# Final-tile LayerNorm tail on the Vector engine: where the centred, gamma-scaled halves are kept, and the waits around them

A Trainium2 kernel in raw Bass, reviewed for correctness before it was run.

## The reference

~~~python
import numpy as np
import jax
import jax.numpy as jnp
def _softmax(x, axis=-1):
    return jax.nn.softmax(x, axis=axis)
def _gelu(x):
    return jax.nn.gelu(x, approximate=True)
def _silu(x):
    return jax.nn.silu(x)
def _sigmoid(x):
    return jax.nn.sigmoid(x)
def _layernorm(x, axis=-1, eps=1e-05):
    m = jnp.mean(x, axis=axis, keepdims=True)
    v = jnp.var(x, axis=axis, keepdims=True)
    return (x - m) / jnp.sqrt(v + eps)
def _scatter_add(tgt, idx, src, axis=0):
    return tgt.at[idx].add(src)
def _segment_sum(src, seg, n):
    return jax.ops.segment_sum(src, seg, n)
kernel_name = 'mk_cond_seq_d1_seqx_r2_b93546'
def setup_inputs(seed: int=0):
    np.random.seed(seed)
    _w = jnp.asarray
    def _rec_inputs():
        import jax
        import jax.numpy as jnp
        _rk = jax.random.key(seed)
        x = -1.528e-05 + 0.9999 * jax.random.normal(jax.random.fold_in(_rk, 1), (8, 512, 1024), jnp.float32)
        _lenS = 512 - jax.random.randint(jax.random.fold_in(_rk, 7), (8,), 0, max(1, 512 // 4) + 1, jnp.int32)
        _lenS2 = 512 - jax.random.randint(jax.random.fold_in(_rk, 8), (8,), 0, max(1, 512 // 4) + 1, jnp.int32)
        itok_B_1_2 = jax.random.randint(jax.random.fold_in(_rk, 11), (8,), 1, 3, jnp.int32)
        return (x, itok_B_1_2)
    x, itok_B_1_2 = _rec_inputs()
    def _L0_cond_setup():
        import jax, jax.numpy as jnp
        import numpy as np
        H = 1024
        K = 512
        R = 3
        B = 8
        S = 1024
        LN_EPS = 1e-05
        key = jax.random.key(seed)
        ks = jax.random.split(key, 8)
        sd_d = 1.0 / np.sqrt(H)
        sd_u = 1.0 / np.sqrt(K)
        return {'role': jax.random.randint(ks[0], (B,), 0, R), 'hidden_states': jax.random.normal(ks[1], (B, S, H), dtype=jnp.float32), 'W_down': jax.random.uniform(ks[2], (R, H, K), jnp.float32, -sd_d, sd_d), 'b_down': jax.random.uniform(ks[3], (R, K), jnp.float32, -sd_d, sd_d), 'W_up': jax.random.uniform(ks[4], (R, K, H), jnp.float32, -sd_u, sd_u), 'b_up': jax.random.uniform(ks[5], (R, H), jnp.float32, -sd_u, sd_u), 'gamma': jnp.ones((R, H), jnp.float32), 'beta': jnp.zeros((R, H), jnp.float32)}
    _L0_cond_all = _L0_cond_setup()
    _L0_cond_in = {k: v for k, v in _L0_cond_all.items() if k in ('W_down', 'b_down', 'W_up', 'b_up', 'gamma', 'beta')}
    del _L0_cond_all
    return {'x': x, 'itok_B_1_2': itok_B_1_2, 'L0_cond_W_down': _L0_cond_in['W_down'], 'L0_cond_b_down': _L0_cond_in['b_down'], 'L0_cond_W_up': _L0_cond_in['W_up'], 'L0_cond_b_up': _L0_cond_in['b_up'], 'L0_cond_gamma': _L0_cond_in['gamma'], 'L0_cond_beta': _L0_cond_in['beta']}
def reference(x, itok_B_1_2, L0_cond_W_down, L0_cond_b_down, L0_cond_W_up, L0_cond_b_up, L0_cond_gamma, L0_cond_beta):
    import jax
    import jax.numpy as jnp
    def _L0_cond_ref(role, hidden_states, W_down, b_down, W_up, b_up, gamma, beta):
        import jax, jax.numpy as jnp
        import numpy as np
        H = 1024
        K = 512
        R = 3
        B = 8
        S = 1024
        LN_EPS = 1e-05
        h = jnp.einsum('bsh,bhk->bsk', hidden_states, W_down[role]) + b_down[role][:, None, :]
        h = jax.nn.gelu(h, approximate=False)
        u = jnp.einsum('bsk,bkh->bsh', h, W_up[role]) + b_up[role][:, None, :]
        y = hidden_states + u
        mean = jnp.mean(y, axis=-1, keepdims=True)
        var = jnp.mean(jnp.square(y - mean), axis=-1, keepdims=True)
        yn = (y - mean) * jax.lax.rsqrt(var + LN_EPS)
        return yn * gamma[role][:, None, :] + beta[role][:, None, :]
    x = _L0_cond_ref(itok_B_1_2, x, L0_cond_W_down, L0_cond_b_down, L0_cond_W_up, L0_cond_b_up, L0_cond_gamma, L0_cond_beta)
    return x
_drawn_inputs = setup_inputs
def setup_inputs(seed=0):
    import zlib
    import numpy as np
    out = dict(_drawn_inputs(seed))
    spreads = {'L0_cond_gamma': (1.0, 0.2), 'L0_cond_beta': (0.0, 0.1)}
    factors = {'L0_cond_b_down': 8.0}
    for name, (base, spread) in spreads.items():
        noise = np.random.default_rng([zlib.crc32(name.encode()), seed]).standard_normal(out[name].shape)
        drawn = base * np.exp(spread * noise) if base else spread * noise
        out[name] = jnp.asarray(drawn.astype(out[name].dtype))
    for name, factor in factors.items():
        out[name] = (out[name] * factor).astype(out[name].dtype)
    return out
~~~

## The kernel before

This version passed the check below.

~~~python
from contextlib import ExitStack
import concourse.bass as bass
from concourse import mybir
P = 128
LN_EPS = 1e-05
ALU = mybir.AluOpType
ACT = mybir.ActivationFunctionType
F32 = mybir.dt.float32
BF16 = mybir.dt.bfloat16
F32R = mybir.dt.float32r
I32 = mybir.dt.int32
def bass_role_adapter_layernorm(
    nc: bass.Bass,
    x: bass.AP,
    xT: bass.AP,
    roles: bass.AP,
    W_down: bass.AP,
    b_down_cols: bass.AP,
    W_up: bass.AP,
    b_up: bass.AP,
    gamma: bass.AP,
    beta: bass.AP,
    out: bass.AP,
):
    B, S, H = x.shape
    R, _, K = W_down.shape
    HC = H // P
    KC = K // P
    NT = S // P
    NLOAD = 4
    CPL = HC // NLOAD
    BANK = 512
    HALVES = H // BANK
    WARM_UP = 12
    assert KC == NLOAD and S == BANK and K == BANK and HALVES == 2 and NT == 4 and CPL == 2
    with ExitStack() as ctx:
        def sb(name, shape, dt):
            return ctx.enter_context(nc.sbuf_tensor(name, shape, dt))
        def sem(name):
            return ctx.enter_context(nc.semaphore(name))
        x_stage = sb("x_stage", [P, NLOAD, CPL * S], F32)
        wd_stage = sb("wd_stage", [P, NLOAD, CPL * K], F32)
        wu_stage = sb("wu_stage", [P, KC, H], F32)
        x_hi = sb("x_hi", [P, NLOAD, CPL * S], F32R)
        x_lo = sb("x_lo", [P, NLOAD, CPL * S], F32R)
        wd_hi = sb("wd_hi", [P, NLOAD, CPL * K], F32R)
        wd_lo = sb("wd_lo", [P, NLOAD, CPL * K], F32R)
        wu_hi = sb("wu_hi", [P, KC, H], F32R)
        wu_lo = sb("wu_lo", [P, KC, H], F32R)
        h_full = sb("h_full", [P, KC, S], F32)
        h_hi = sb("h_hi", [P, KC, S], F32R)
        h_lo = sb("h_lo", [P, KC, S], F32R)
        rows = sb("rows", [P, NT, H], F32)
        b_up_row = sb("b_up_row", [P, H], F32)
        gamma_row = sb("gamma_row", [P, H], F32)
        beta_row = sb("beta_row", [P, H], F32)
        b_down_all = sb("b_down_all", [P, R * KC], F32)
        roles_sb = sb("roles_sb", [1, B], I32)
        row_sum = sb("row_sum", [P, NT], F32)
        neg_mean = sb("neg_mean", [P, NT], F32)
        neg_mean_scaled = sb("neg_mean_scaled", [P, NT], F32)
        half_sums = sb("half_sums", [P, HALVES], F32)
        first_mean = sb("first_mean", [P, 2], F32)
        neg_shift = sb("neg_shift", [P, 1], F32)
        last_mean = sb("last_mean", [P, 1], F32)
        first_var_eps = sb("first_var_eps", [P, 1], F32)
        square_shift = sb("square_shift", [P, 1], F32)
        known_var = sb("known_var", [P, 1], F32)
        squares = sb("squares", [P, H], BF16)
        var = sb("var", [P, NT], F32)
        half_var = sb("half_var", [P, HALVES], F32)
        var_eps = sb("var_eps", [P, NT], F32)
        rstd = sb("rstd", [P, NT], F32)
        eps = sb("eps", [P, 1], F32)
        unused = sb("unused", [P, 1], F32)
        minus_half = sb("minus_half", [P, 1], F32)
        down_ps = ctx.enter_context(nc.psum_tensor("down_ps", [P, KC, BANK], F32))
        up_ps = ctx.enter_context(nc.psum_tensor("up_ps", [P, 2, H], F32))
        roles_landed = sem("roles_landed")
        b_down_landed = sem("b_down_landed")
        b_up_landed = sem("b_up_landed")
        gamma_landed = sem("gamma_landed")
        beta_landed = sem("beta_landed")
        x_landed = [sem(f"x_landed{i}") for i in range(NLOAD)]
        wd_landed = [sem(f"wd_landed{i}") for i in range(NLOAD)]
        first_x_landed = sem("first_x_landed")
        first_wd_landed = sem("first_wd_landed")
        wu_landed = [sem(f"wu_landed{i}") for i in range(KC)]
        rows_landed = [sem(f"rows_landed{t}") for t in range(NT)]
        stored = [sem(f"stored{t}") for t in range(NT)]
        last_stored = sem("last_stored")
        x_hi_ready = sem("x_hi_ready")
        wd_hi_ready = sem("wd_hi_ready")
        first_x_hi = sem("first_x_hi")
        first_wd_hi = sem("first_wd_hi")
        wu_hi_ready = sem("wu_hi_ready")
        h_full_ready = sem("h_full_ready")
        h_hi_ready = sem("h_hi_ready")
        x_split = sem("x_split")
        wd_split = sem("wd_split")
        wu_split = sem("wu_split")
        h_split = sem("h_split")
        d_part_used = sem("d_part_used")
        down_ready = sem("down_ready")
        up_ready = sem("up_ready")
        last_half_ready = sem("last_half_ready")
        biased = sem("biased")
        summed = sem("summed")
        last_half_summed = sem("last_half_summed")
        first_mean_ready = sem("first_mean_ready")
        shift_ready = sem("shift_ready")
        last_mean_ready = sem("last_mean_ready")
        square_shift_ready = sem("square_shift_ready")
        known_var_ready = sem("known_var_ready")
        scaled_mean_ready = sem("scaled_mean_ready")
        mean_ready = sem("mean_ready")
        var_ready = sem("var_ready")
        half_var_ready = sem("half_var_ready")
        first_var_eps_ready = sem("first_var_eps_ready")
        zeros_ready = sem("zeros_ready")
        constants_ready = sem("constants_ready")
        var_eps_ready = sem("var_eps_ready")
        rstd_ready = sem("rstd_ready")
        scaled = sem("scaled")
        normed = sem("normed")
        def load_role(eng, batch):
            return eng.value_load(roles_sb[0:1, bass.ds(batch, 1)], min_val=0, max_val=R - 1)
        last_tile = up_ps[:, (NT - 1) % 2, :]
        PIECES = (slice(0, BANK), slice(BANK, BANK + BANK // 2), slice(BANK + BANK // 2, H))
        centred = h_full[:, :, :].rearrange("p (t i) s -> p t (i s)", t=2)
        def is_first(batch):
            return isinstance(batch, int) and batch == 0
        def is_last(batch):
            return isinstance(batch, int) and batch == B - 1
        block = ctx.enter_context(nc.Block())
        @block.sync
        def _(sp):
            def x_src(batch):
                return xT[batch].rearrange("(p n c) s -> p n (c s)", n=NLOAD, c=CPL)
            def wd_src(role):
                return W_down[role].rearrange("(p n c) k -> p n (c k)", n=NLOAD, c=CPL)
            def load_x_part(batch, i):
                sp.dma_start(x_stage[:, i, :], x_src(batch)[:, i, :]).then_inc(x_landed[i], 16)
            def load_wd_part(role, i):
                sp.dma_start(wd_stage[:, i, :], wd_src(role)[:, i, :]).then_inc(wd_landed[i], 16)
            def load_ahead(batch, role, i):
                sp.wait_ge(x_split, NLOAD * (batch - 1) + i + 1)
                load_x_part(batch, i)
                sp.wait_ge(wd_split, NLOAD * (batch - 1) + i + 1)
                load_wd_part(role, i)
            def load_wu_part(role, i):
                sp.dma_start(wu_stage[:, i, :], W_up[role, i * P:(i + 1) * P, :]).then_inc(wu_landed[i], 16)
            def load_rows(b, t):
                if not is_first(b):
                    sp.wait_ge(stored[t], 16 * b)
                sp.dma_start(rows[:, t, :], x[b, t * P:(t + 1) * P, :]).then_inc(rows_landed[t], 16)
            def load_role_row(row, param, role, landed):
                sp.dma_start(row[:, :], param[bass.ds(role, 1), :].partition_broadcast(P)).then_inc(landed, 16)
            def store_last(t):
                b = B - 1
                sp.wait_ge(normed, NT * b + t + 1)
                sp.dma_start(out[b, t * P:(t + 1) * P, :], rows[:, t, :]).then_inc(stored[t], 16)
            def steps(b):
                first, last = is_first(b), is_last(b)
                role = load_role(sp, b)
                load_rows(b, 0)
                load_rows(b, 1)
                if not first:
                    load_rows(b, 2)
                    sp.wait_ge(normed, NT * b)
                load_role_row(gamma_row, gamma, role, gamma_landed)
                load_role_row(beta_row, beta, role, beta_landed)
                if first:
                    load_rows(b, 2)
                load_rows(b, 3)
                if last:
                    return
                next_role = load_role(sp, b + 1)
                if first:
                    for i in range(1, NLOAD):
                        load_ahead(1, next_role, i)
                for i in range(KC):
                    sp.wait_ge(wu_split, KC * b + i + 1)
                    load_wu_part(next_role, i)
                sp.wait_ge(biased, NT * (b + 1))
                load_role_row(b_up_row, b_up, next_role, b_up_landed)
                if isinstance(b, int) and b + 2 == B:
                    return
                role_after = load_role(sp, b + 2)
                for i in range(NLOAD):
                    load_ahead(b + 2, role_after, i)
            sp.dma_start(x_stage[:, 0, 0:S], x_src(0)[:, 0, 0:S]).then_inc(first_x_landed, 16)
            sp.dma_start(x_stage[:, 0, S:CPL * S], x_src(0)[:, 0, S:CPL * S]).then_inc(x_landed[0], 16)
            sp.wait_ge(roles_landed, 16)
            first_role = load_role(sp, 0)
            sp.dma_start(wd_stage[:, 0, 0:K], wd_src(first_role)[:, 0, 0:K]).then_inc(first_wd_landed, 16)
            sp.dma_start(wd_stage[:, 0, K:CPL * K], wd_src(first_role)[:, 0, K:CPL * K]).then_inc(wd_landed[0], 16)
            for i in range(1, NLOAD):
                load_x_part(0, i)
                load_wd_part(first_role, i)
            for i in range(KC):
                load_wu_part(first_role, i)
            load_ahead(1, load_role(sp, 1), 0)
            load_role_row(b_up_row, b_up, first_role, b_up_landed)
            steps(0)
            with sp.Fori(1, B - 2) as b:
                steps(b)
            steps(B - 2)
            steps(B - 1)
            for t in range(NT - 1):
                store_last(t)
            for i, piece in enumerate(PIECES):
                sp.wait_ge(normed, NT * B + i)
                sp.dma_start(out[B - 1, (NT - 1) * P:NT * P, piece], rows[:, NT - 1, piece]).then_inc(last_stored, 16)
            for t in range(NT - 1):
                sp.wait_ge(stored[t], 16 * B)
            sp.wait_ge(stored[NT - 1], 16 * (B - 1))
            sp.wait_ge(last_stored, 16 * len(PIECES))
        @block.tensor
        def _(pe):
            PASSES = ((wd_hi, x_hi), (wd_hi, x_lo), (wd_lo, x_hi))
            def down(n, c, kc, down_pass, start=False, stop=False):
                wd_part, x_part = PASSES[down_pass]
                return pe.matmul(down_ps[:, kc, :], wd_part[:, n, c * K + kc * P:c * K + (kc + 1) * P],
                                 x_part[:, n, c * S:(c + 1) * S], start=start, stop=stop)
            def up(t, kc, halves=range(HALVES)):
                for h_part, wu_part in ((h_hi, wu_hi), (h_hi, wu_lo), (h_lo, wu_hi)):
                    for i in halves:
                        half = slice(i * BANK, (i + 1) * BANK)
                        mm = pe.matmul(up_ps[:, t % 2, half], h_part[:, kc, t * P:(t + 1) * P], wu_part[:, kc, half],
                                       start=(kc == 0 and h_part is h_hi and wu_part is wu_hi),
                                       stop=(kc == KC - 1 and h_part is h_lo))
                return mm
            def steps(b):
                first = is_first(b)
                if not first:
                    pe.wait_ge(h_split, KC * b)
                for n in range(NLOAD // 2):
                    parts = NLOAD * b + n + 1
                    chunks_apart = first and n == 0
                    for down_pass in range(len(PASSES)):
                        if down_pass == 0 and not chunks_apart:
                            pe.wait_ge(x_hi_ready, parts)
                            pe.wait_ge(wd_hi_ready, parts)
                        elif down_pass == 1:
                            pe.wait_ge(x_split, parts)
                        elif down_pass == 2:
                            pe.wait_ge(wd_split, parts)
                        for c in range(CPL):
                            if chunks_apart and down_pass == 0:
                                pe.wait_ge(*((first_x_hi, 1) if c == 0 else (x_hi_ready, 1)))
                                pe.wait_ge(*((first_wd_hi, 1) if c == 0 else (wd_hi_ready, 1)))
                            for kc in range(KC):
                                mm = down(n, c, kc, down_pass, start=(n == 0 and down_pass == 0 and c == 0))
                    mm.then_inc(d_part_used, 1)
                for kc in range(KC):
                    for n in range(NLOAD // 2, NLOAD):
                        if kc == 0:
                            pe.wait_ge(x_split, NLOAD * b + n + 1)
                            pe.wait_ge(wd_split, NLOAD * b + n + 1)
                        for c in range(CPL):
                            for down_pass in range(len(PASSES)):
                                mm = down(n, c, kc, down_pass,
                                          stop=(n == NLOAD - 1 and c == CPL - 1 and down_pass == len(PASSES) - 1))
                    mm.then_inc(down_ready, 1)
                for t in range(NT):
                    if t < 2:
                        if not first:
                            pe.wait_ge(summed, NT * b - 2 + t + 1)
                    else:
                        pe.wait_ge(summed, NT * b + t - 1)
                    if is_last(b) and t == NT - 1:
                        for i in range(HALVES):
                            for kc in range(KC):
                                mm = up(t, kc, [i])
                            mm.then_inc(last_half_ready, 1)
                        continue
                    for kc in range(KC):
                        if t == 0:
                            pe.wait_ge(wu_split, KC * b + kc + 1)
                            pe.wait_ge(h_split, KC * b + kc + 1)
                        mm = up(t, kc)
                    mm.then_inc(up_ready, 1)
            pe.wait_ge(zeros_ready, 1)
            for _ in range(WARM_UP):
                pe.matmul(up_ps[:, 0, 0:BANK], squares[:, 0:P], squares[:, 0:BANK], start=True, stop=True)
            steps(0)
            with pe.Fori(1, B - 1) as b:
                steps(b)
            steps(B - 1)
        @block.scalar
        def _(act):
            def round_x_part(batch, i):
                act.wait_ge(x_landed[i], 16 * (batch + 1))
                act.copy(x_hi[:, i, :], x_stage[:, i, :]).then_inc(x_hi_ready, 1)
            def round_wd_part(batch, i):
                act.wait_ge(wd_landed[i], 16 * (batch + 1))
                act.copy(wd_hi[:, i, :], wd_stage[:, i, :]).then_inc(wd_hi_ready, 1)
            def round_next_x(b, i):
                if i < NLOAD // 2:
                    act.wait_ge(d_part_used, (NLOAD // 2) * b + i + 1)
                else:
                    act.wait_ge(down_ready, KC * (b + 1))
                round_x_part(b + 1, i)
            def round_next_part(b, i):
                round_next_x(b, i)
                round_wd_part(b + 1, i)
            def round_wu(b, i):
                act.wait_ge(wu_landed[i], 16 * (b + 1))
                act.copy(wu_hi[:, i, :], wu_stage[:, i, :]).then_inc(wu_hi_ready, 1)
            def store(b, t):
                act.wait_ge(normed, NT * b + t + 1)
                act.dma_start(out[b, t * P:(t + 1) * P, :], rows[:, t, :]).then_inc(stored[t], 16)
            def gelu(b, kc, role):
                act.wait_ge(down_ready, KC * b + kc + 1)
                if not is_first(b):
                    act.wait_ge(normed, NT * b)
                bias = b_down_all[:, bass.ds(role * KC + kc, 1)]
                act.activation(h_full[:, kc, :], down_ps[:, kc, :], ACT.Gelu, bias=bias).then_inc(h_full_ready, 1)
                act.wait_ge(h_full_ready, KC * b + kc + 1)
                act.copy(h_hi[:, kc, :], h_full[:, kc, :]).then_inc(h_hi_ready, 1)
            def variance(b, t):
                tiles = NT * b + t + 1
                act.wait_ge(summed, tiles)
                act.mul(neg_mean_scaled[:, t:t + 1], row_sum[:, t:t + 1], -1.0 / H * H ** -0.5).then_inc(scaled_mean_ready, 1)
                act.mul(neg_mean[:, t:t + 1], row_sum[:, t:t + 1], -1.0 / H).then_inc(mean_ready, 1)
                act.wait_ge(scaled_mean_ready, tiles)
                act.activation(squares[:, :], rows[:, t, :], ACT.Square, bias=neg_mean_scaled[:, t:t + 1],
                               scale=H ** -0.5, accum_out=var[:, t:t + 1]).then_inc(var_ready, 1)
            def last_variance():
                second = slice(BANK, H)
                act.wait_ge(last_half_summed, 1)
                act.mul(first_mean[:, 0:1], half_sums[:, 0:1], -1.0 / BANK * H ** -0.5).then_inc(first_mean_ready, 1)
                act.mul(first_mean[:, 1:2], half_sums[:, 0:1], -1.0 / BANK).then_inc(first_mean_ready, 1)
                act.wait_ge(first_mean_ready, 1)
                act.activation(squares[:, 0:BANK], last_tile[:, 0:BANK], ACT.Square, bias=first_mean[:, 0:1],
                               scale=H ** -0.5, accum_out=half_var[:, 0:1]).then_inc(half_var_ready, 1)
                act.wait_ge(last_half_summed, 2)
                act.activation(squares[:, second], last_tile[:, second], ACT.Square,
                               scale=H ** -0.5, accum_out=half_var[:, 1:2]).then_inc(half_var_ready, 1)
            def first_steps():
                role = load_role(act, 0)
                for i in range(KC):
                    round_wu(0, i)
                gelu(0, 0, role)
                round_next_part(0, 0)
                gelu(0, 1, role)
                gelu(0, 2, role)
                gelu(0, 3, role)
                round_next_part(0, 1)
                variance(0, 0)
                round_next_part(0, 2)
                variance(0, 1)
                store(0, 0)
                round_next_part(0, 3)
                variance(0, 2)
                store(0, 1)
            def steps(b):
                last = is_last(b)
                role = load_role(act, b)
                act.wait_ge(up_ready, NT * b)
                round_wu(b, 0)
                variance(b - 1, NT - 1)
                store(b - 1, NT - 2)
                for i in range(1, KC):
                    round_wu(b, i)
                store(b - 1, NT - 1)
                if not last:
                    round_next_part(b, 0)
                    round_next_x(b, 1)
                gelu(b, 0, role)
                if not last:
                    round_wd_part(b + 1, 1)
                gelu(b, 1, role)
                gelu(b, 2, role)
                gelu(b, 3, role)
                if not last:
                    round_next_part(b, 2)
                    round_next_part(b, 3)
                variance(b, 0)
                variance(b, 1)
                if not last:
                    store(b, 0)
                variance(b, 2)
                if not last:
                    store(b, 1)
            act.dma_start(roles_sb[:, :], roles).then_inc(roles_landed, 16)
            act.dma_start(b_down_all[:, :], b_down_cols).then_inc(b_down_landed, 16)
            act.wait_ge(constants_ready, 2)
            act.activation(unused[:, :], eps[:, :], ACT.Gelu)
            act.wait_ge(first_x_landed, 16)
            act.copy(x_hi[:, 0, 0:S], x_stage[:, 0, 0:S]).then_inc(first_x_hi, 1)
            act.wait_ge(x_landed[0], 16)
            act.copy(x_hi[:, 0, S:CPL * S], x_stage[:, 0, S:CPL * S]).then_inc(x_hi_ready, 1)
            act.wait_ge(first_wd_landed, 16)
            act.copy(wd_hi[:, 0, 0:K], wd_stage[:, 0, 0:K]).then_inc(first_wd_hi, 1)
            act.wait_ge(wd_landed[0], 16)
            act.copy(wd_hi[:, 0, K:CPL * K], wd_stage[:, 0, K:CPL * K]).then_inc(wd_hi_ready, 1)
            for i in range(1, NLOAD):
                round_x_part(0, i)
                round_wd_part(0, i)
            act.wait_ge(roles_landed, 16)
            act.wait_ge(b_down_landed, 16)
            first_steps()
            with act.Fori(1, B - 1) as b:
                steps(b)
            steps(B - 1)
            last_variance()
        @block.gpsimd
        def _(pool):
            def inverse_deviation(b, t):
                pool.wait_ge(var_ready, NT * b + t + 1)
                pool.tensor_tensor(var_eps[:, t:t + 1], var[:, t:t + 1], eps[:, :], ALU.add).then_inc(var_eps_ready, 1)
                pool.wait_ge(var_eps_ready, NT * b + t + 1)
                pool.tensor_tensor(rstd[:, t:t + 1], var_eps[:, t:t + 1], minus_half[:, :],
                                   ALU.pow).then_inc(rstd_ready, 1)
            def last_inverse_deviation():
                t = NT - 1
                pool.wait_ge(half_var_ready, 1)
                pool.tensor_tensor(first_var_eps[:, :], half_var[:, 0:1], eps[:, :], ALU.add).then_inc(first_var_eps_ready, 1)
                pool.wait_ge(shift_ready, 1)
                pool.tensor_tensor(square_shift[:, :], neg_shift[:, :], neg_shift[:, :], ALU.mult).then_inc(square_shift_ready, 1)
                pool.wait_ge(square_shift_ready, 1)
                pool.wait_ge(first_var_eps_ready, 1)
                pool.tensor_tensor(known_var[:, :], first_var_eps[:, :], square_shift[:, :],
                                   ALU.subtract).then_inc(known_var_ready, 1)
                pool.wait_ge(known_var_ready, 1)
                pool.wait_ge(half_var_ready, 2)
                pool.tensor_tensor(var_eps[:, t:t + 1], half_var[:, 1:2], known_var[:, :], ALU.add).then_inc(var_eps_ready, 1)
                pool.wait_ge(var_eps_ready, NT * B)
                pool.tensor_tensor(rstd[:, t:t + 1], var_eps[:, t:t + 1], minus_half[:, :],
                                   ALU.pow).then_inc(rstd_ready, 1)
            pool.memset(eps[:, :], LN_EPS).then_inc(constants_ready, 1)
            pool.memset(minus_half[:, :], -0.5).then_inc(constants_ready, 1)
            pool.wait_ge(constants_ready, 2)
            with pool.Fori(0, B - 1) as b:
                for t in range(NT):
                    inverse_deviation(b, t)
            for t in range(NT - 1):
                inverse_deviation(B - 1, t)
            last_inverse_deviation()
        @block.vector
        def _(dve):
            def split_x_part(batch, i):
                dve.wait_ge(x_hi_ready, NLOAD * batch + i + 1)
                dve.tensor_tensor(x_lo[:, i, :], x_stage[:, i, :], x_hi[:, i, :].bitcast(F32),
                                  ALU.subtract).then_inc(x_split, 1)
            def split_wd_part(batch, i):
                dve.wait_ge(wd_hi_ready, NLOAD * batch + i + 1)
                dve.tensor_tensor(wd_lo[:, i, :], wd_stage[:, i, :], wd_hi[:, i, :].bitcast(F32),
                                  ALU.subtract).then_inc(wd_split, 1)
            def split_wu(b, i):
                dve.wait_ge(wu_hi_ready, KC * b + i + 1)
                dve.tensor_tensor(wu_lo[:, i, :], wu_stage[:, i, :], wu_hi[:, i, :].bitcast(F32),
                                  ALU.subtract).then_inc(wu_split, 1)
            def split_h(b, kc):
                dve.wait_ge(h_hi_ready, KC * b + kc + 1)
                dve.tensor_tensor(h_lo[:, kc, :], h_full[:, kc, :], h_hi[:, kc, :].bitcast(F32),
                                  ALU.subtract).then_inc(h_split, 1)
            def bias_tile(b, t):
                if t == 0:
                    dve.wait_ge(b_up_landed, 16 * (b + 1))
                dve.wait_ge(rows_landed[t], 16 * (b + 1))
                dve.tensor_tensor(rows[:, t, :], rows[:, t, :], b_up_row[:, :], ALU.add).then_inc(biased, 1)
            def sum_tile(b, t):
                dve.wait_ge(biased, NT * b + t + 1)
                dve.wait_ge(up_ready, NT * b + t + 1)
                dve.scalar_tensor_tensor(out=rows[:, t, :], in0=up_ps[:, t % 2, :], scalar=1.0,
                                         in1=rows[:, t, :], op0=ALU.mult, op1=ALU.add,
                                         accum_out=row_sum[:, t:t + 1]).then_inc(summed, 1)
            def sum_first_half():
                t, half = NT - 1, slice(0, BANK)
                dve.wait_ge(biased, NT * B)
                dve.wait_ge(last_half_ready, 1)
                dve.scalar_tensor_tensor(out=last_tile[:, half], in0=last_tile[:, half], scalar=1.0,
                                         in1=rows[:, t, half], op0=ALU.mult, op1=ALU.add,
                                         accum_out=half_sums[:, 0:1]).then_inc(last_half_summed, 1)
            def sum_second_half():
                t, half = NT - 1, slice(BANK, H)
                dve.wait_ge(first_mean_ready, 2)
                dve.wait_ge(last_half_ready, 2)
                dve.scalar_tensor_tensor(out=last_tile[:, half], in0=last_tile[:, half], scalar=first_mean[:, 1:2],
                                         in1=rows[:, t, half], op0=ALU.add, op1=ALU.add,
                                         accum_out=half_sums[:, 1:2]).then_inc(last_half_summed, 1)
            def last_norm():
                t = NT - 1
                dve.wait_ge(last_half_summed, 2)
                dve.tensor_scalar(neg_shift[:, :], half_sums[:, 1:2], -1.0 / H, None, ALU.mult).then_inc(shift_ready, 1)
                dve.wait_ge(shift_ready, 1)
                dve.tensor_tensor(last_mean[:, :], first_mean[:, 1:2], neg_shift[:, :],
                                  ALU.add).then_inc(last_mean_ready, 1)
                dve.wait_ge(last_mean_ready, 1)
                for i, mean in enumerate((last_mean, neg_shift)):
                    half = slice(i * BANK, (i + 1) * BANK)
                    dve.wait_ge(half_var_ready, i + 1)
                    dve.scalar_tensor_tensor(out=last_tile[:, half], in0=last_tile[:, half], scalar=mean[:, :],
                                             in1=gamma_row[:, half], op0=ALU.add, op1=ALU.mult).then_inc(scaled, 1)
                dve.wait_ge(half_var_ready, 2)
                dve.wait_ge(rstd_ready, NT * B)
                for i, piece in enumerate(PIECES):
                    dve.wait_ge(scaled, NT * B + min(i, 1))
                    dve.scalar_tensor_tensor(out=rows[:, t, piece], in0=last_tile[:, piece],
                                             scalar=rstd[:, t:t + 1], in1=beta_row[:, piece],
                                             op0=ALU.mult, op1=ALU.add).then_inc(normed, 1)
            def centre_tile(b, t):
                if t == 0:
                    dve.wait_ge(gamma_landed, 16 * (b + 1))
                dve.wait_ge(mean_ready, NT * b + t + 1)
                dve.scalar_tensor_tensor(out=centred[:, t % 2, :], in0=rows[:, t, :], scalar=neg_mean[:, t:t + 1],
                                         in1=gamma_row[:, :], op0=ALU.add, op1=ALU.mult).then_inc(scaled, 1)
            def finish_tile(b, t):
                if t == 0:
                    dve.wait_ge(beta_landed, 16 * (b + 1))
                dve.wait_ge(var_ready, NT * b + t + 1)
                dve.wait_ge(rstd_ready, NT * b + t + 1)
                dve.wait_ge(scaled, NT * b + t + 1)
                dve.scalar_tensor_tensor(out=rows[:, t, :], in0=centred[:, t % 2, :], scalar=rstd[:, t:t + 1],
                                         in1=beta_row[:, :], op0=ALU.mult, op1=ALU.add).then_inc(normed, 1)
            def first_steps():
                for i in range(KC):
                    split_wu(0, i)
                split_h(0, 0)
                split_x_part(1, 0)
                split_wd_part(1, 0)
                split_h(0, 1)
                split_h(0, 2)
                split_h(0, 3)
                for t in range(NT):
                    bias_tile(0, t)
                sum_tile(0, 0)
                split_x_part(1, 1)
                split_wd_part(1, 1)
                centre_tile(0, 0)
                finish_tile(0, 0)
                split_x_part(1, 2)
                sum_tile(0, 1)
                split_wd_part(1, 2)
                centre_tile(0, 1)
                split_x_part(1, 3)
                finish_tile(0, 1)
                sum_tile(0, 2)
                split_wd_part(1, 3)
                centre_tile(0, 2)
                finish_tile(0, 2)
            def down_steps(b):
                last = is_last(b)
                sum_tile(b - 1, NT - 1)
                split_wu(b, 0)
                centre_tile(b - 1, NT - 1)
                split_wu(b, 1)
                finish_tile(b - 1, NT - 1)
                split_wu(b, 2)
                split_wu(b, 3)
                for t in range(NT - 1):
                    bias_tile(b, t)
                if not last:
                    split_x_part(b + 1, 0)
                    split_wd_part(b + 1, 0)
                split_h(b, 0)
                if not last:
                    split_x_part(b + 1, 1)
                split_h(b, 1)
                if not last:
                    split_wd_part(b + 1, 1)
                split_h(b, 2)
                bias_tile(b, NT - 1)
                split_h(b, 3)
            def steps(b):
                down_steps(b)
                split_x_part(b + 1, 2)
                split_wd_part(b + 1, 2)
                sum_tile(b, 0)
                split_x_part(b + 1, 3)
                centre_tile(b, 0)
                split_wd_part(b + 1, 3)
                finish_tile(b, 0)
                for t in range(1, NT - 1):
                    sum_tile(b, t)
                    centre_tile(b, t)
                    finish_tile(b, t)
            def last_steps():
                b = B - 1
                down_steps(b)
                for t in range(NT - 2):
                    sum_tile(b, t)
                    centre_tile(b, t)
                    finish_tile(b, t)
                sum_tile(b, NT - 2)
                centre_tile(b, NT - 2)
                sum_first_half()
                finish_tile(b, NT - 2)
                sum_second_half()
                last_norm()
            dve.memset(squares[:, 0:BANK], 0.0).then_inc(zeros_ready, 1)
            for i in range(NLOAD):
                split_x_part(0, i)
                split_wd_part(0, i)
            first_steps()
            with dve.Fori(1, B - 1) as b:
                steps(b)
            last_steps()
def kernel(**inputs):
    import numpy as np
    import concourse.bacc as bacc
    from concourse.bass_utils import run_bass_kernel_spmd
    x = np.ascontiguousarray(inputs["x"])
    roles = np.ascontiguousarray(inputs["itok_B_1_2"])
    b_down = np.ascontiguousarray(inputs["L0_cond_b_down"])
    R, K = b_down.shape
    arrays = {
        "x": x,
        "xT": np.ascontiguousarray(x.transpose(0, 2, 1)),
        "roles": roles.reshape(1, -1),
        "W_down": np.ascontiguousarray(inputs["L0_cond_W_down"]),
        "b_down_cols": np.ascontiguousarray(b_down.reshape(R, K // P, P).transpose(2, 0, 1).reshape(P, -1)),
        "W_up": np.ascontiguousarray(inputs["L0_cond_W_up"]),
        "b_up": np.ascontiguousarray(inputs["L0_cond_b_up"]),
        "gamma": np.ascontiguousarray(inputs["L0_cond_gamma"]),
        "beta": np.ascontiguousarray(inputs["L0_cond_beta"]),
    }
    nc = bacc.Bacc("TRN2", target_bir_lowering=False, num_devices=1)
    args = [nc.dram_tensor(name, a.shape, mybir.dt.from_np(a.dtype), kind="ExternalInput").ap()
            for name, a in arrays.items()]
    out = nc.dram_tensor("out", x.shape, mybir.dt.from_np(x.dtype), kind="ExternalOutput").ap()
    bass_role_adapter_layernorm(nc, *args, out)
    result = run_bass_kernel_spmd(nc, [arrays], core_ids=[0])
    return result.results[0]["out"]
~~~

## The change

The last tile of the last batch is normalised in two 512-column halves to shorten the kernel's tail. The change writes the centred, gamma-scaled halves into the SBUF buffer `centred`, as every other tile already does, instead of back over `last_tile` in PSUM. ScalarE's Square pass still reads `last_tile` unmodified, so VectorE no longer waits for each half's variance before scaling. The final multiply-add by `rstd` and `beta` then takes all its operands from SBUF.

~~~diff
--- before.py
+++ after.py
@@ -491,16 +491,15 @@
                                   ALU.add).then_inc(last_mean_ready, 1)
                 dve.wait_ge(last_mean_ready, 1)
                 for i, mean in enumerate((last_mean, neg_shift)):
                     half = slice(i * BANK, (i + 1) * BANK)
-                    dve.wait_ge(half_var_ready, i + 1)
-                    dve.scalar_tensor_tensor(out=last_tile[:, half], in0=last_tile[:, half], scalar=mean[:, :],
+                    dve.scalar_tensor_tensor(out=centred[:, t % 2, half], in0=last_tile[:, half], scalar=mean[:, :],
                                              in1=gamma_row[:, half], op0=ALU.add, op1=ALU.mult).then_inc(scaled, 1)
                 dve.wait_ge(half_var_ready, 2)
                 dve.wait_ge(rstd_ready, NT * B)
                 for i, piece in enumerate(PIECES):
                     dve.wait_ge(scaled, NT * B + min(i, 1))
-                    dve.scalar_tensor_tensor(out=rows[:, t, piece], in0=last_tile[:, piece],
+                    dve.scalar_tensor_tensor(out=rows[:, t, piece], in0=centred[:, t % 2, piece],
                                              scalar=rstd[:, t:t + 1], in1=beta_row[:, piece],
                                              op0=ALU.mult, op1=ALU.add).then_inc(normed, 1)
             def centre_tile(b, t):
                 if t == 0:
~~~

## The check

The check is the build for the chip, then a run in the instruction-level simulator with its race detector on. The run must end, and the outputs must be finite and agree with the reference within bounds. The ways it can end:

A. it passes
B. a data race: two accesses to the same memory (SBUF, PSUM or DRAM) that nothing orders, a PSUM bank conflict among them
C. a semaphore race: a wait that different increments can meet, or an increment or clear that is not ordered with a wait and can change what the wait sees
D. deadlock or hang: instructions wait on each other for ever, whether the build finds the cycle, the simulator stops, or the run times out
E. NaN or inf turns up in an output or on the way
F. wrong values: finite, but they differ from the reference by more than the check allows
G. a read of memory that was never written or still holds another tile's data, or an access out of bounds
H. the build refuses the kernel: no space, an operand or instruction that the hardware rules do not allow, or a check of the builder such as low-precision accumulation
I. the chip stops the program with an error

## The review, before the run

**Buffer now written.** `centred` is `h_full` viewed as two slots. With t = 3, `centred[:, t % 2, half]` is slot 1, which is `h_full[:, 2:4, :]`.
- Earlier users in batch 7 are `gelu`, the `h_hi` copy and `split_h` for kc 2 and 3, then `centre_tile(7, 1)` and `finish_tile(7, 1)`.
- `centre_tile(7, 1)` already overwrote the slot in the passing version.
- `last_norm` starts with `dve.wait_ge(last_half_summed, 2)`, raised by `sum_second_half`, which follows `finish_tile(7, 1)` in VectorE's order.
- `finish_tile(7, 2)` uses slot 0, and no later gelu exists. Safe.

**Read back.** `scaled` gets 4 × 7 = 28 increments from batches 0 to 6 and 3 from tiles 0 to 2 of batch 7, so 31. The two halves bring it to 32 and 33.
- The pieces wait for `NT * B + min(i, 1)`, which is 32, 33, 33.
- Piece 0 covers half 0; pieces 1 and 2 cover half 1. Every element read has been written and waited for.

**Other semaphores.** `half_var_ready` rises to 2 from ScalarE alone. GpSimd still waits for 1 and 2, and VectorE still waits for 2 before the final pieces. `normed` still receives three increments, matching the sync engine's `NT * B + i`. No wait lost its producer, so no hang and no ambiguous count.

**Scalars.** `first_mean[:, 1:2]` is covered by `first_mean_ready` ≥ 2 in `sum_second_half`. `neg_shift` and `last_mean` are each waited for on their own semaphore. GpSimd only reads `neg_shift`.

**Output rows.** `rows[:, 3, :]` was last read by the two half sums on VectorE. ScalarE's last Squares read PSUM, so nothing else is using these rows.

**PSUM, the doubtful place.** `last_tile` is `up_ps[:, 1, :]`. Each half is one 2 KiB bank across all 128 partitions.
- ScalarE reads the first bank in `act.activation(squares[:, 0:BANK], last_tile[:, 0:BANK], ...)` and the second in the matching Square.
- VectorE reads the same banks through `in0=last_tile[:, half]`.
- The removed `dve.wait_ge(half_var_ready, i + 1)` was the only edge from each Square's completion to VectorE's access of that bank.

What remains does not replace it.
- `first_mean_ready` is raised by the two `act.mul` instructions issued before the first Square.
- `last_half_summed` is VectorE's own signal. Reaching 2 also releases the second Square, so that Square and the scaling are released together.
- `shift_ready` and `last_mean_ready` are VectorE's own.
- `half_var_ready` ≥ 2 is now awaited only after both scaling instructions.

By byte hazards this is harmless, since both sides only read. PSUM is stricter: the Trainium skill's PSUM page says two engines must not access one bank and quadrant at once. It reports ScalarE-read against VectorE-read raising a collision, with wrong data for the readers.

By estimated time the overlap is unlikely. The second Square takes about (172 + 512) / 1.2 ≈ 570 ns. VectorE first runs two tiny instructions and a half of about (120 + 512) / 0.96 ≈ 660 ns. The first Square runs beneath `finish_tile(7, 2)` and `sum_second_half`. That margin is timing, not ordering. A detector working from semaphore order would see two unordered engines in one bank, for both halves. A detector counting only pairs with a write, or only real overlap, would stay quiet.

The version before never relied on this. Its overlapping pairs, such as the first Square beside `sum_second_half`, use different banks.

**Build rules and numerics.** The shapes are [P, 512] and the quarter pieces. `centred` is already indexed by `t % 2` in `centre_tile`. Each scaling instruction has one PSUM tensor input. The arithmetic is unchanged fp32.

The least trust goes to the scaling loop's `in0=last_tile[:, half]`, unordered against the two Squares.

Chances: A 0.37, B 0.56, C 0.01, D 0.01, E 0.01, F 0.01, G 0.01, H 0.01, I 0.01.

Forecast: B

## The result

The version failed with a data race.

~~~text
PsumBankConflict: PSUM bank conflict (core 0): DVE READ(up_ps) and the earlier Activation READ(up_ps) both use PSUM bank 6, partitions 0-31, and nothing orders them: the earlier instruction is Activation instruction #289 and engine DVE is only synchronized with Activation instructions through #288. Two engines may not access one 2048-byte PSUM bank within the same 32-partition quadrant at the same time, reads included and whether or not their bytes overlap (here partitions 0-127 on Activation and 0-127 on DVE): the bank is one single-ported RAM per partition and the hardware does not arbitrate. On trn2 the NEFF runs to completion and NRT reports TRAINIUM_NC_ERROR_TYPE_PSUM_COLLISION (NRT_EXEC_COMPLETED_WITH_ERR, code 1004), a colliding read can return corrupted data and a colliding Activation or DVE write is mostly dropped; measured for every pairing of a PE write, an Activation read or write and a DVE read or write in one block, clean across quadrants and across banks. Order the two with a semaphore wait, or put them on different banks. (neuron-cc's scheduler fences such pairs, in a pass concourse does not run; Tile serializes the accesses to each PSUM bank.)
Prior Instruction I-1603 : ACT Activation wait:S[first_mean_ready]>=1 out=[dt.bfloat16@squares_set:[[1024, 128], [1, 512]], dt.float32@half_var_set:[[2, 128], [1, 1]]] in=[dt.float32@up_ps_set+1024:[[2048, 128], [1, 512]], dt.float32@first_mean_set:[[2, 128], [1, 1]], 0.03125, 0] func=ActivationFunctionType.Square  update:S[half_var_ready]++1
Current Instruction I-1947 : DVE TensorScalarPtr wait:S[last_mean_ready]>=1 out=[dt.float32@h_full_set+1024:[[2048, 128], [1, 512]]] in=[dt.float32@up_ps_set+1024:[[2048, 128], [1, 512]], dt.float32@last_mean_set:[[1, 128], [1, 1]], dt.float32@gamma_row_set:[[1024, 128], [1, 512]]] op0=AluOpType.add reverse0=False op1=AluOpType.mult reverse1=False apply_transpose=False is_tensor_scalar_addr=False is_scalar_tensor_tensor=True is_tensor_tensor_scan=False negate_second_output=False  update:S[scaled]++1
~~~

## The repair

A later version passed the same check. Against the failing version:

~~~diff
--- before.py
+++ after.py
@@ -492,6 +492,7 @@
                 dve.wait_ge(last_mean_ready, 1)
                 for i, mean in enumerate((last_mean, neg_shift)):
                     half = slice(i * BANK, (i + 1) * BANK)
+                    dve.wait_ge(half_var_ready, i + 1)
                     dve.scalar_tensor_tensor(out=centred[:, t % 2, half], in0=last_tile[:, half], scalar=mean[:, :],
                                              in1=gamma_row[:, half], op0=ALU.add, op1=ALU.mult).then_inc(scaled, 1)
                 dve.wait_ge(half_var_ready, 2)
~~~

## Why

**The lines.** The fault lies in the loop of `last_norm`. The change removed `dve.wait_ge(half_var_ready, i + 1)` while keeping `in0=last_tile[:, half]`. VectorE therefore still reads PSUM there, in the banks that ScalarE reads for its two Squares.

**The bank.** `last_tile` is `up_ps[:, 1, :]`, since (4 − 1) % 2 = 1. Both instructions in the message read `up_ps_set+1024`, which is element 1024: the start of slot 1, first half. A run of 512 fp32 elements fills one 2 KiB bank. The message calls it bank 6. This agrees with four banks for `down_ps` (0 to 3), then `up_ps` with slot 0 in 4 and 5 and slot 1 in 6 and 7.

**The two instructions.** I-1603 waits for `first_mean_ready` ≥ 1 and increments `half_var_ready`, so it is the first Square in `last_variance`. I-1947 reads `last_mean` and writes `h_full_set+1024`, which is `centred` slot 1. It is the i = 0 trip of the loop.

**What orders them.** In code order ScalarE issues two `act.mul` instructions, each raising `first_mean_ready`, and then the Square.
- VectorE's latest wait on ScalarE before the loop is `dve.wait_ge(first_mean_ready, 2)` in `sum_second_half`. It covers ScalarE up to the second `act.mul`.
- This fits the tool's count: VectorE is synchronised through Activation instruction #288, and the Square is #289.
- The remaining waits in `last_norm` before the loop are on `last_half_summed`, `shift_ready` and `last_mean_ready`, all raised by VectorE itself.
- `half_var_ready` ≥ 2 and `rstd_ready` are awaited only after the loop.

No chain of semaphores reaches the Square's completion, so the checker reports the pair. The ground the message gives is the missing order, and both accesses are reads.

**How the wait became removable in appearance.** While the scaling wrote back over `last_tile`, the wait also kept VectorE from overwriting bytes that the Square still had to read. Writing to `centred` ends that byte hazard. It leaves the bank hazard, because both engines still read the same bank.

**The repair.** It restores `dve.wait_ge(half_var_ready, i + 1)` in the loop and changes nothing else. `half_var_ready` is incremented by the Squares themselves, in ScalarE's order. A value of 1 means the first Square is done and 2 means the second is done. The i = 0 trip is thus ordered after the first Square in bank 6, and the i = 1 trip after the second Square in bank 7. This is a real order on completion, so it cures the fault. The `centred` destination stays in the repaired version, which passes, so the SBUF buffer was not the cause. The unchanged `dve.wait_ge(half_var_ready, 2)` after the loop comes too late to help either trip.

**What is not settled.** Only the first pair was reported. By the same reading the second Square and the i = 1 trip in bank 7 were also unordered; no run of a version with only the first wait restored is shown. The message also does not show whether the two reads overlapped in simulated time.

## On a chip

It can do harm on a chip if the two reads overlap in time. The Trainium skill's PSUM page reports that a ScalarE read and a VectorE read of one bank and quadrant raised the collision error in every run of a test built to overlap, mostly with wrong data for the readers. The tool message names the same error, code 1004, and says that a colliding read can return corrupted data. Whether they would overlap in this kernel is not shown; the review's estimate makes it unlikely, but nothing in the code prevents it.

## The review in hindsight

The review was right and named the cause, both instructions and the letter. The deciding step was to ask what else carries an edge from each Square to VectorE once the wait is gone, and to find that `first_mean_ready` comes from "the two `act.mul` instructions issued before the first Square". The tool's #288 against #289 matches that step.

It also kept byte hazards apart from bank hazards, and saw that a read beside a read is still a conflict in PSUM. The 0.37 it left on a pass came from not knowing whether the checker judges by order or by actual overlap, and whether it counts a pair of reads, which the printed code could not decide. No real flaw shows in the argument.

## What to carry to other kernels

When a result is redirected from PSUM to SBUF, the wait that protected the overwritten bytes can look unnecessary. Before removing it, check whether the instruction still reads PSUM, and whether another engine can be in the same bank and 32-partition quadrant. Two reads of one PSUM bank and quadrant by different engines need an order as much as a read and a write do. An earlier semaphore from that other engine covers at most its instructions up to the one that raised it, so count which instruction that is.
